# A change to a kernel

A Trainium2 kernel in Tile for eight cores. Each change is traced through the code before it is run; then its result is given, and at the end why.

## The inputs

From the reference program:

~~~python
kernel_name = 'mk_hybrid_d1_jaxref_r8_09f96b'
~~~

The reference program's inputs, by name, type and shape, before any split over the cores:

~~~text
L0_attn_a_x: bfloat16 [4, 256, 256]
L0_attn_a_w_dq: bfloat16 [192, 256]
L0_attn_a_w_uq: bfloat16 [256, 192]
L0_attn_a_w_dkv: bfloat16 [64, 256]
L0_attn_a_w_uk: bfloat16 [256, 64]
L0_attn_a_w_uv: bfloat16 [256, 64]
L0_attn_a_w_qr: bfloat16 [1024, 192]
L0_attn_a_w_kr: bfloat16 [1024, 256]
L0_attn_a_w_out: bfloat16 [256, 256]
L0_attn_b_Wq: bfloat16 [256, 256]
L0_attn_b_Wk: bfloat16 [256, 64]
L0_attn_b_Wv: bfloat16 [256, 64]
L0_attn_b_Wo: bfloat16 [256, 256]
L0_ffn_router_w: bfloat16 [8, 256]
L0_ffn_Wg: bfloat16 [8, 688, 256]
L0_ffn_Wu: bfloat16 [8, 688, 256]
L0_ffn_Wd: bfloat16 [8, 256, 688]
~~~

## The kernel

This version passes the check below. Parts that the changes do not touch are left out, as marked.

~~~python
import ml_dtypes
import numpy as np
import concourse.bass as bass
import concourse.tile as tile
from concourse import mybir
BF = mybir.dt.bfloat16
F32 = mybir.dt.float32
ACTF = mybir.ActivationFunctionType
ALU = mybir.AluOpType
AX = mybir.AxisListType
NEG = -1.0e30
P = 128
CAP = 64
def input_shard_spec():
    return {"L0_attn_a_x": (("core_a", "core_b"), None, None)}
def _tables():
    k = np.arange(P)
    tri = (k[None, :] >= k[:, None]).astype(np.float64)
    ident = np.eye(P)
    rot = np.zeros((P, P))
    for h in range(2):
        for d in range(32):
            rot[h * 64 + d + 32, h * 64 + d] = -1.0
            rot[h * 64 + d, h * 64 + d + 32] = 1.0
    inv = 1.0 / 10000.0 ** (np.arange(0, 64, 2) / 64.0)
    fr = np.arange(256)[:, None] * inv[None, :]
    cos = np.concatenate([np.cos(fr)] * 4, axis=1).T
    sin = np.concatenate([np.sin(fr)] * 4, axis=1).T
    iota = np.tile(np.arange(1, CAP + 1.0)[None, :], (P, 1))
    const = np.concatenate([ident, rot, tri, cos, sin, iota], axis=1)
    madd = np.concatenate([np.zeros((P, P)), np.where(tri.T > 0, 0.0, NEG), np.full((P, P), NEG)], axis=1)
    invb = 1.0 / 10000.0 ** (np.arange(4) / 4.0)
    fb = np.arange(256)[:, None] * invb[None, :]
    cb = np.repeat(np.cos(fb), 2, axis=1)
    sb = np.repeat(np.sin(fb), 2, axis=1)
    sb[:, 0::2] *= -1.0
    hv = np.repeat(np.arange(2.0), P)[:, None]
    rb = np.concatenate([cb, sb, hv], axis=1).reshape(2, P, 17).transpose(1, 0, 2).reshape(P, 34)
    return const, madd, rb
def kernel(tc: tile.TileContext, ins: dict, outs: list) -> None:
    nc = tc.nc
    bf = ml_dtypes.bfloat16
    E = mybir.EngineType
    const_n, madd_n, rb_n = _tables()
    c_const = nc.inline_tensor(const_n.astype(bf), name="c_const")
    c_madd = nc.inline_tensor(madd_n.astype(bf), name="c_madd")
    c_rb = nc.inline_tensor(rb_n.astype(np.float32), name="c_rb")
    x = ins["L0_attn_a_x"][:, :, :].flatten_outer_dims()
    W = {k.replace("L0_", ""): (v[:, :] if len(v.shape) == 2 else v[:, :, :]) for k, v in ins.items()}
    from contextlib import ExitStack
    with ExitStack() as es:
        cp = es.enter_context(tc.sbuf_pool(name="cp", bufs=1))
        wk = es.enter_context(tc.sbuf_pool(name="wk", bufs=2))
        pu = es.enter_context(tc.psum_pool(name="pu", bufs=3))
        psm = es.enter_context(tc.psum_pool(name="psm", bufs=2))
        def U(name):
            return pu.tile([P, 2, 512], F32, name=name, tag="u")
        def S(shape, name, dt=F32):
            return psm.tile(shape, dt, name=name, tag="s")
        def sb(shape, name, dt=BF):
            return cp.tile(shape, dt, name=name)
        es.enter_context(tc.manual_schedule(engines={E.PE, E.Activation, E.DVE, E.Pool}))
        xt = sb([P, 2, 256], "xt")
        nc.sync.dma_start(out=xt[:], in_=x.rearrange("(b p) c -> p b c", p=128))
        const = sb([P, 896 + CAP], "const")
        nc.scalar.dma_start(out=const[:, 0:128], in_=c_const[:, 0:128])
        ident = const[:, 0:128]
        rotp = const[:, 128:256]
        tri = const[:, 256:384]
        rope = const[:, 384:896].rearrange("p (a t) -> p a t", a=2)
# ... lines 71 to 89 left out
        cqT = sb([P, 2, 128], "cqT")
        nc.gpsimd.memset(cqT[0:64, 1, :], 0.0)
        ckvT = sb([65, 256], "ckvT")
        nc.gpsimd.memset(ckvT[64:65, :], 1.0)
        wuk_p = sb([65, 2, 2, 4, 16], "wuk_p")
        nc.gpsimd.memset(wuk_p[64:65], 0.0)
        wuv_x = sb([65, 16, 17], "wuv_x")
        nc.gpsimd.memset(wuv_x[:, :, 16:17], 0.0)
        nc.gpsimd.memset(wuv_x[64:65], 0.0)
        nc.gpsimd.memset(wuv_x[64:65, :, 16:17], 1.0)
        qn = sb([P, 2, 4, 4, 32], "qn")
        kn = sb([P, 2, 8, 32], "kn")
        vb = sb([P, 2, 8, 9], "vb")
        junk = sb([P, 2], "junk")
        nc.scalar.activation(junk[:, 0:1], ones[:], ACTF.Exp)
        vpid = nc.vector.partition_id()
        half = nc.vector.snap(vpid % 2)
        peer = nc.vector.snap(
            nc.s_assert_within(
                vpid + 1 - (vpid % 2) * 2,
                0,
                7,
                skip_runtime_bounds_check_because="vpid is 0..7 and its pair differs in bit 0",
            )
        )
        h128 = half * 128
        m128 = 128 - half * 128
        zeros = sb([P, 512], "zeros")
        nc.vector.memset(zeros[:], 0.0)
        wuq_p = sb([P, 2, 8, 2, 64], "wuq_p")
        nc.vector.memset(wuq_p[:], 0.0)
        wd5n = sb([P, 8, 2, 128], "wd5n")
        nc.vector.memset(wd5n[:, :, :, 0:80], 0.0)
# ... lines 123 to 129 left out
        for e0 in (0, 4):
# ... lines 131 to 134 left out
            for i in range(0, 4, step):
                rs_ = slice((e0 + i) * 256, (e0 + i + step) * 256)
                nc.sync.dma_start_transpose(out=wdA[:, :, rs_], in_=Wd2[rs_, 0:640])
        wg = [wgA[:, :, e * 688 : (e + 1) * 688] for e in range(8)]
        wu = [wuA[:, :, e * 688 : (e + 1) * 688] for e in range(8)]
        wd = [wdA[:, :, e * 256 : (e + 1) * 256] for e in range(8)]
        wqkv = sb([P, 2, 384], "wqkv")
        wob = sb([P, 2, 256], "wob")
        nc.sync.dma_start(out=wqkv[:, :, 256:320], in_=W["attn_b_Wk"].rearrange("(k p) c -> p k c", p=128))
        nc.sync.dma_start(out=wqkv[:, :, 320:384], in_=W["attn_b_Wv"].rearrange("(k p) c -> p k c", p=128))
        nc.sync.dma_start(out=wqkv[:, :, 0:256], in_=W["attn_b_Wq"].rearrange("(k p) c -> p k c", p=128))
        nc.sync.dma_start(out=wob[:], in_=W["attn_b_Wo"].rearrange("(k p) c -> p k c", p=128))
        madd = sb([P, 384], "madd")
        nc.sync.dma_start(out=madd[:], in_=c_madd[:, :])
        def warm(n, cols=512):
            u = U("warm")
            for _ in range(n):
                nc.tensor.matmul(u[:, 0, 0:cols], zeros[:, 0:128], zeros[:, 0:cols], start=True, stop=True)
        def layernorm(src, dst, n, nm):
            st = wk.tile([P, 2, 6], F32, name="st", tag="st")
            mv = wk.tile([P, 2, 2], F32, name="mv", tag="mv")
            rs = wk.tile([P, 2], F32, name="rs", tag="rs")
            for i in range(n):
                nc.vector.bn_stats(out=st[:, i, :], in_=src[:, i, :])
                nc.vector.bn_aggr(out=mv[:, i, :], in_=st[:, i, :])
            nc.vector.tensor_scalar(rs[:, 0:n], mv[:, 0:n, 1], 1e-5, None, op0=ALU.add)
            nc.gpsimd.tensor_tensor(rs[:, 0:n], rs[:, 0:n], mhalf[:, 0:n], op=ALU.pow)
            for i in range(n):
                nc.vector.tensor_scalar(
                    dst[:, i, :], src[:, i, :], mv[:, i, 0:1], rs[:, i : i + 1], op0=ALU.subtract, op1=ALU.mult
                )
        def softmax_ok(ok, o, nh, hd):
            nc.vector.tensor_scalar(ok, o[:, :, hd], 1e30, None, op0=ALU.is_le)
            nc.vector.scalar_tensor_tensor(ok, o[:, :, hd], 1e-20, ok, op0=ALU.is_ge, op1=ALU.mult)
        def not_all(ok, nh, nm):
            cnt = S([1, nh], "cnt")
            nc.tensor.matmul(cnt[:], ones[:], ok, start=True, stop=True)
            cs = wk.tile([1, 1], F32, name="cs", tag="cs")
            nc.vector.tensor_reduce(out=cs[:], in_=cnt[:], axis=AX.X, op=ALU.add)
            fl = sb([1, 1], "fl" + nm, mybir.dt.int32)
            nc.vector.tensor_scalar(fl[:], cs[:], nh * 128 - 0.5, None, op0=ALU.is_lt)
            return fl
        def load_flag(fl, engines=mybir.ALL_ENGINES):
            return nc.values_load(
                fl[0:1, 0:1],
                engines=engines,
                min_val=0,
                max_val=1,
                skip_runtime_bounds_check_because="a comparison gives 0 or 1",
            )
        def finish_attn(o, nh, hd, wT, xin, xout, ok=None):
            rc = wk.tile([P, nh], F32, name="rc", tag="rc")
            nc.vector.reciprocal(rc[:], o[:, :, hd])
            on = wk.tile([P, 256], BF, name="on", tag="on")
            nc.vector.tensor_tensor(
                on[:].rearrange("p (h d) -> p h d", d=hd),
                o[:, :, 0:hd],
                rc[:].unsqueeze(2).to_broadcast([P, nh, hd]),
                op=ALU.mult,
            )
            oT = wk.tile([P, 2, 128], BF, name="oT", tag="oT")
            if ok is not None:
                warm(2)
            t = U("tp")
            tv = t[:].rearrange("p a b -> p (a b)").bitcast(BF)[:, 0:256].rearrange("p (k t) -> p k t", k=2)
            for k in range(2):
                nc.tensor.transpose(tv[:, k, :], on[:, k * 128 : (k + 1) * 128], ident)
            nc.scalar.copy(oT[:], tv)
            if ok is not None:
                softmax_ok(ok, o, nh, hd)
                warm(1)
            y = U("y")[:, 0, 0:256]
            for k in range(2):
                nc.tensor.matmul(y, oT[:, k, :], wT[:, k, :], start=(k == 0), stop=(k == 1))
            nc.vector.tensor_tensor(xout, y, xin, op=ALU.add)
        def slow_head(s, scale, masks, vals, out):
            sm = wk.tile([P, 256], F32, name="sm", tag="sm")
            for b in range(2):
                bs = slice(b * 128, (b + 1) * 128)
                nc.vector.tensor_tensor(sm[:, bs], s[:, bs], masks[b], op=ALU.add)
            nm = wk.tile([P, 2], F32, name="nm", tag="nm")
            nc.vector.tensor_reduce(out=nm[:, 0:1], in_=sm[:], axis=AX.X, op=ALU.max, negate=True)
            nc.vector.tensor_scalar(nm[:, 1:2], nm[:, 0:1], scale, None, op0=ALU.mult)
            p = wk.tile([P, 2, 128], BF, name="p2", tag="p2")
            nc.scalar.activation(p[:].rearrange("p b t -> p (b t)"), sm[:], ACTF.Exp, bias=nm[:, 1:2], scale=scale)
            t = S([P, 2, 128], "tp2", BF)
            for b in range(2):
                nc.tensor.transpose(t[:, b, :], p[:, b, :], ident)
            pT = wk.tile([P, 2, 128], BF, name="pT2", tag="pT2")
            nc.vector.tensor_copy(pT[:], t[:])
            for b in range(2):
                nc.tensor.matmul(out, pT[:, b, :], vals[b], start=(b == 0), stop=(b == 1))
        wdT = sb([P, 2, 256], "wdT")
        xn = sb([P, 2, 256], "xn")
        xnT = sb([P, 2, 256], "xnT")
        xoT = sb([P, 2, 128], "xoT")
# ... lines 231 to 238 left out
        SC_A = float(1.0 / np.sqrt(80.0))
        pts = []
        def keys_mm(hf):
            u = U("k")
            uv = u[:].rearrange("p b (c t) -> p (b c) t", c=2)
            for i in range(4):
                c = hf * 4 + i
                for k in range(2):
                    nc.tensor.matmul(
                        uv[:, i, :], wkrT[:, k, c * 128 : (c + 1) * 128], xnT[:, k, :], start=(k == 0), stop=(k == 1)
                    )
            return uv
        def keys_out(hf, uv):
            for b in range(2):
                c0 = hf * 4 + b * 2
                nc.scalar.copy(km[:, c0 : c0 + 2, :], uv[:, 2 * b : 2 * b + 2, :])
        def keys_rope(hf):
            for b in range(2):
                c0 = hf * 4 + b * 2
                for a in range(2):
                    nc.vector.tensor_tensor(
                        kk[:, a, c0 : c0 + 2, :],
                        km[:, c0 : c0 + 2, :],
                        rope[:, a, :].unsqueeze(1).to_broadcast([P, 2, 256]),
                        op=ALU.mult,
                    )
        def queries_rope(b):
            for a in range(2):
                nc.vector.tensor_tensor(
                    qt[:, a, 4 * b : 4 * b + 4, :],
                    qm[:, 4 * b : 4 * b + 4, :],
                    rope[:, a, bass.ds(h128, 128)].unsqueeze(1).to_broadcast([P, 4, 128]),
                    op=ALU.mult,
                )
        def queries_turn(b):
            cs = slice(4 * b, 4 * b + 4)
            for a, rm, u, copy in (
                (0, rotp, U("qq")[:, 0, :], nc.vector.tensor_copy),
                (1, rotm[:], S([P, 512], "qq1")[:], nc.scalar.copy),
            ):
                nc.tensor.matmul(u, ident, qt[:, a, cs, :].rearrange("p c t -> p (c t)"), start=True, stop=False)
                nc.tensor.matmul(u, rm, qt[:, 1 - a, cs, :].rearrange("p c t -> p (c t)"), start=False, stop=True)
                copy(qq[:, a, cs, :], u.rearrange("p (c t) -> p c t", c=4))
        def content_queries(b, copy):
            u = U("qc")
            uv = u[:, 0, :].rearrange("p (c t) -> p c t", c=4)
            for i in range(4):
                for k in range(2):
                    nc.tensor.matmul(
                        uv[:, i, :],
                        wuq_p[:, k, 4 * b + i, :, :].rearrange("p g d -> p (g d)"),
                        cqT[:, k, :],
                        start=(k == 0),
                        stop=(k == 1),
                    )
            copy(qc[:, 4 * b : 4 * b + 4, :], uv)
        def mla_parts(c):
            return (
                (kk[:, 0, c, :], qq[:, 0, c, :]),
                (kk[:, 1, c, :], qq[:, 1, c, :]),
                (kc[:, c // 4, :], qc[:, c, :]),
            )
        def mla_mask(j):
            nc.vector.tensor_tensor(
                pts[j][:], pts[j][:], mmul[:, bass.ds(m128, 256)].unsqueeze(1).to_broadcast([P, 4, 256]), op=ALU.mult
            )
        def mla_scores_T(j, mask=True):
            u = U("st")
            for cc in range(2):
                for b in range(2):
                    col = (cc * 2 + b) * 128
                    for pi, (kp, qp) in enumerate(mla_parts(2 * j + cc)):
                        for hh in range(2):
                            rr = slice(64 * hh, 64 * hh + 64)
                            nc.tensor.matmul(
                                u[:, hh, col : col + 128],
                                kp[rr, b * 128 : (b + 1) * 128],
                                qp[rr, :],
                                start=(cc == 0 and b == 0 and pi == 0),
                                stop=(cc == 1 and b == 1 and pi == 2),
                            )
            pt = wk.tile([P, 4, 256], BF, name="pt", tag="pt", bufs=3)
            nc.scalar.activation(
                pt[:].rearrange("p a t -> p (a t)"), u[:].rearrange("p a t -> p (a t)"), ACTF.Exp, scale=SC_A
            )
            pts.append(pt)
            if mask:
                mla_mask(j)
        def mla_pv(j):
            for hh in range(2):
                for cc in range(2):
                    h = 4 * j + 2 * cc + hh
                    for b in range(2):
                        nc.tensor.matmul(
                            o[:, h, :],
                            pts[j][:, hh * 2 + cc, b * 128 : (b + 1) * 128],
                            va[:, b, h, :],
                            start=(b == 0),
                            stop=(b == 1),
                        )
        warm(6)
        t = S([P, 2, 256], "tp", BF)
        for k in range(2):
            for b in range(2):
                nc.tensor.transpose(
                    t[:, k, b * 96 : b * 96 + 96], wdq_n[:, b, k * 128 : (k + 1) * 128], ident[0:96, 0:96]
                )
            nc.tensor.transpose(t[:, k, 192:256], wdkv_n[:, k * 128 : (k + 1) * 128], ident[0:64, 0:64])
        warm(2)
        layernorm(xt, xn, 2, "a")
        wuk_n = sb([P, 2, 64], "wuk_n")
        nc.gpsimd.dma_start(out=wuk_n[:], in_=W["attn_a_w_uk"].rearrange("(b p) c -> p b c", p=128))
        wuv_n = sb([P, 2, 64], "wuv_n")
        nc.gpsimd.dma_start(out=wuv_n[:], in_=W["attn_a_w_uv"].rearrange("(b p) c -> p b c", p=128))
        rw_n = sb([8, 256], "rw_n")
        nc.gpsimd.dma_start(out=rw_n[:], in_=W["ffn_router_w"][:, :])
        rb = sb([P, 2, 17], "rb", F32)
        nc.gpsimd.dma_start(out=rb[:].rearrange("p a t -> p (a t)"), in_=c_rb[:, :])
        nc.gpsimd.dma_start(
            out=wd5n[:, :, :, 80:128], in_=W["ffn_Wd"].rearrange("e (b p) i -> p e b i", p=128)[:, :, :, 640:688]
        )
        nc.gpsimd.memset(qn[:], 0.0)
        nc.gpsimd.memset(kn[:], 0.0)
        nc.scalar.copy(wdT[:], t[:])
        t = S([P, 2, 2, 128], "tp", BF)
        for b in range(2):
            for k in range(2):
                nc.tensor.transpose(t[:, k, b, :], xn[:, b, k * 128 : (k + 1) * 128], ident)
        nc.scalar.copy(xnT[:], t[:].rearrange("p k b t -> p k (b t)"))
        nc.vector.tensor_copy(xoT[:], xnT[:, :, bass.ds(h128, 128)])
        rotm = sb([P, 128], "rotm")
        nc.vector.tensor_scalar(rotm[:], rotp, -1.0, None, op0=ALU.mult)
        mmul = sb([P, 384], "mmul")
        nc.vector.memset(mmul[:, 0:128], 1.0)
        nc.vector.tensor_copy(mmul[:, 128:256], tri)
        nc.vector.memset(mmul[:, 256:384], 0.0)
        warm(2)
        uk0 = keys_mm(0)
        t = S([P, 2, 128], "cq")
        for c in range(2):
            for k in range(2):
                nc.tensor.matmul(
                    t[:, c, :], wdT[:, k, c * 64 : c * 64 + 128], xoT[:, k, :], start=(k == 0), stop=(k == 1)
                )
        nc.vector.tensor_copy(cqT[:, 0, :], t[:, 0, :])
# ... lines 384 to 423 left out
        for s_ in range(2):
            nc.tensor.matmul(
                t[:, s_, :], wuk_p[:, s_, :, :, :].rearrange("p g a d -> p (g a d)"), ckvT[:], start=True, stop=True
            )
        nc.vector.tensor_copy(kc[:], t[:])
        content_queries(0, nc.scalar.copy)
        mla_scores_T(0, False)
        keys_rope(1)
        u = U("va")
        for b in range(2):
            nc.tensor.matmul(
                u[:, b, 0:272],
                ckvT[:, b * 128 : (b + 1) * 128],
                wuv_x[:].rearrange("p h d -> p (h d)"),
                start=True,
                stop=True,
            )
        nc.vector.tensor_copy(va[:].rearrange("p b h d -> p b (h d)"), u[:, :, 0:272])
# ... lines 442 to 446 left out
        mla_scores_T(2)
        mla_pv(0)
        mla_scores_T(3)
        mla_pv(1)
        mla_pv(2)
        mla_pv(3)
        xown = xt[:, bass.ds(half, 1), :].rearrange("p o c -> p (o c)")
        x1 = sb([P, 1, 256], "x1", F32)
        rwT = sb([P, 2, 8], "rwT")
        t = S([P, 2, 8], "tp", BF)
        for k in range(2):
            nc.tensor.transpose(t[:, k, :], rw_n[:, k * 128 : (k + 1) * 128], ident[0:8, 0:8])
        nc.scalar.copy(rwT[:], t[:])
        ok1 = sb([P, 24], "ok1")
        finish_attn(o, 16, 16, woT, xown, x1[:, 0, :], ok1[:, 0:16])
        def slow_mla():
            masks = [madd[:, bass.ds(m128 + b * 128, 128)] for b in range(2)]
            o2 = U("o2")[:, 0, 0:272].rearrange("p (h d) -> p h d", d=17)
            for s_ in range(2):
                with tc.For_i(0, 4, 1) as ci:
                    cd = bass.ds(ci + 4 * s_, 1)
                    qs = wk.tile([P, 3, 128], BF, name="qs", tag="qs")
                    ks = wk.tile([P, 2, 256], BF, name="ks", tag="ks")
                    for a in range(2):
                        nc.vector.tensor_copy(qs[:, a, :], qq[:, a, cd, :].rearrange("p o t -> p (o t)"))
                        nc.vector.tensor_copy(ks[:, a, :], kk[:, a, cd, :].rearrange("p o t -> p (o t)"))
                    nc.vector.tensor_copy(qs[:, 2, :], qc[:, cd, :].rearrange("p o t -> p (o t)"))
                    for hh in range(2):
                        rr = slice(64 * hh, 64 * hh + 64)
                        hd = bass.ds(ci * 2 + (8 * s_ + hh), 1)
                        s = U("s2")[:, 0, 0:256]
                        for a in range(3):
                            kp = ks[rr, a, :] if a < 2 else kc[rr, s_, :]
                            nc.tensor.matmul(s, qs[rr, a, :], kp, start=(a == 0), stop=(a == 2))
                        slow_head(
                            s,
                            SC_A,
                            masks,
                            [va[:, b, hd, :].rearrange("p o d -> p (o d)") for b in range(2)],
                            o2[:, hd, :].rearrange("p o d -> p (o d)"),
                        )
            finish_attn(o2, 16, 16, woT, xown, x1[:, 0, :])
        def center_T(xin, fast=True):
            st = wk.tile([P, 6], F32, name="st1", tag="st1")
            mv = wk.tile([P, 2], F32, name="mv1", tag="mv1")
            rs = wk.tile([P, 1], F32, name="rs1", tag="rs1")
            nc.vector.bn_stats(out=st[:], in_=xin[:, 0, :])
            nc.vector.bn_aggr(out=mv[:], in_=st[:])
            xc = wk.tile([P, 256], BF, name="xc", tag="xc")
            nc.vector.tensor_scalar(xc[:], xin[:, 0, :], mv[:, 0:1], None, op0=ALU.subtract)
            nc.gpsimd.tensor_scalar(rs[:], mv[:, 1:2], 1e-5, None, op0=ALU.add)
            nc.gpsimd.tensor_tensor(rs[:], rs[:], mhalf[:, 0:1], op=ALU.pow)
            xT = wk.tile([P, 2, 128], BF, name="xT", tag="xT")
            t = S([P, 2, 128], "tp", BF)
            for k in range(2):
                nc.tensor.transpose(t[:, k, :], xc[:, k * 128 : (k + 1) * 128], ident)
            if fast:
                warm(1)
            nc.vector.tensor_copy(xT[:], t[:])
            return xc, xT, rs
        def gates(lg, m8, sel, rs, nb, cm):
            nc.vector.tensor_tensor(nb[:], nb[:], rs[:], op=ALU.mult)
            th = wk.tile([P, 8], F32, name="th", tag="th")
            nc.scalar.activation(th[:], lg[:], ACTF.Tanh, bias=nb[:, 0:1], scale=rs[:, 0:1])
            nc.vector.tensor_scalar(th[:], th[:], 1.0, 0.5, op0=ALU.add, op1=ALU.mult)
            nc.vector.tensor_tensor(cm[:], th[:], sel[:], op=ALU.mult)
        def slow_moe(xin, acc):
# ... lines 514 to 517 left out
            xn1 = wk.tile([P, 256], BF, name="xn1", tag="xn1")
            nc.vector.tensor_scalar(xn1[:], xc[:], rs[:, 0:1], None, op0=ALU.mult)
            m8 = wk.tile([P, 8], F32, name="m8", tag="m8")
            nc.vector.max(m8[:], lg[:])
            sel = wk.tile([P, 8], BF, name="sel", tag="sel")
            nc.vector.tensor_scalar(sel[:], lg[:], m8[:, 1:2], None, op0=ALU.is_ge)
            nb = wk.tile([P, 1], F32, name="nb", tag="nb")
            nc.vector.tensor_scalar(nb[:], m8[:, 0:1], m8[:, 1:2], -0.5, op0=ALU.add, op1=ALU.mult)
            cm = wk.tile([P, 8], F32, name="cms", tag="cms")
            gates(lg, m8, sel, rs, nb, cm)
            xnT1 = wk.tile([P, 2, 128], BF, name="xnT1", tag="oT")
# ... lines 529 to 532 left out
            accf = wk.tile([P, 256], F32, name="accf", tag="sm")
            nc.vector.tensor_copy(accf[:], xin[:, 0, :])
            with tc.For_i(0, 8, 1) as ei:
                hd = []
                for hf in range(2):
# ... lines 538 to 550 left out
                    sg = wk.tile([P, 384], BF, name="sg", tag="sg")
                    nc.scalar.activation(sg[:], u[:, 0, 0:384], ACTF.Silu)
                    h = wk.tile([P, 6, CAP], BF, name="h", tag="h", bufs=7)
# ... lines 554 to 566 left out
                ysc = wk.tile([P, 256], F32, name="ysc", tag="ysc")
# ... lines 568 to 570 left out
        def moe(xin, acc, nm, ok, nh, slow_attention):
# ... lines 572 to 590 left out
            xn1 = wk.tile([P, 256], BF, name="xn1", tag="xn1")
            nc.vector.tensor_scalar(xn1[:], xc[:], rs[:, 0:1], None, op0=ALU.mult)
            m8 = wk.tile([P, 8], F32, name="m8", tag="m8")
            nc.vector.max(m8[:], lg[:])
            sel = wk.tile([P, 8], BF, name="sel", tag="sel")
# ... lines 596 to 599 left out
            nb = wk.tile([P, 1], F32, name="nb", tag="nb")
            nc.vector.tensor_scalar(nb[:], m8[:, 0:1], m8[:, 1:2], -0.5, op0=ALU.add, op1=ALU.mult)
            posm = wk.tile([P, 8], BF, name="posm", tag="posm")
            nc.vector.tensor_tensor(posm[:], pos[:], sel[:], op=ALU.mult)
            G = wk.tile([P, 8, CAP], BF, name="G", tag="G")
            xg = wk.tile([P, 8, 2, CAP], BF, name="xg", tag="xg")
            groups = ((0, 2), (2, 3), (5, 3))
            def one_hot(e0, n):
                nc.vector.tensor_tensor(
                    G[:, e0 : e0 + n, :],
                    iota.unsqueeze(1).to_broadcast([P, n, CAP]),
                    posm[:, e0 : e0 + n].unsqueeze(2).to_broadcast([P, n, CAP]),
                    op=ALU.is_equal,
                )
            def gather(e0, n):
                u = S([P, 2, n, CAP], "xg")
                for k in range(2):
                    nc.tensor.matmul(
                        u[:, k, :, :].rearrange("p e s -> p (e s)"),
                        xn1[:, k * 128 : (k + 1) * 128],
                        G[:, e0 : e0 + n, :].rearrange("p e s -> p (e s)"),
                        start=True,
                        stop=True,
                    )
                nc.scalar.copy(xg[:, e0 : e0 + n, :, :].rearrange("p e k s -> p k e s"), u[:])
            hs = {}
            ys = {}
            def gate_up(e, c_lo, c_hi, uu):
# ... lines 628 to 639 left out
                sg = wk.tile([P, n * CAP], BF, name="sg", tag="sg")
                nc.scalar.activation(sg[:], uu[:, 0, 0 : n * CAP], ACTF.Silu)
                h = wk.tile([P, n, CAP], BF, name="h", tag="h", bufs=7)
# ... lines 643 to 647 left out
            def down(p2, y):
                for c in range(6):
                    for i in range(2):
                        e = 2 * p2 + i
                        rhs = wd[e][:, c, :] if c < 5 else wd5[:, e, :]
                        nc.tensor.matmul(y[64 * i : 64 * i + 64, :], hs[e, c], rhs, start=(c == 0), stop=(c == 5))
                yb = wk.tile([P, 256], BF, name="yb", tag="yb")
                nc.scalar.copy(yb[:], y)
                ys[p2] = yb
            def combine(p2):
                nc.tensor.matmul(out, CT[:, p2, :], ys[p2][:], start=(p2 == 0), stop=(p2 == 3))
# ... lines 659 to 663 left out
            cm = wk.tile([P, 8], F32, name="cm", tag="cm")
            gates(lg, m8, sel, rs, nb, cm)
            nc.vector.tensor_scalar(ok[:, nh : nh + 8], posm[:], CAP + 0.5, None, op0=ALU.is_le)
            GC = wk.tile([P, 8, CAP], BF, name="GC", tag="GC")
# ... lines 668 to 675 left out
            CT = wk.tile([P, 4, 128], BF, name="CT", tag="CT")
# ... lines 677 to 700 left out
        moe(x1, x2, "m1", ok1, 16, slow_mla)
        nc.scalar.activation(junk[:, 1:2], x2[:, 0, 0:1], ACTF.Exp)
        kvo = sb([P, 136], "kvo")
        vo = kvo[:, 64:136].rearrange("p (h d) -> p h d", d=9)
        nc.vector.memset(vo[:, :, 8:9], 1.0)
        kva = sb([P, 8, 136], "kva")
        KT = sb([P, 2, 2, 128], "KT")
        qT = sb([P, 2, 4, 128], "qT")
        SC_B = float(1.0 / np.sqrt(8.0))
        rbh = rb[:, bass.ds(half, 1), :].rearrange("p o t -> p (o t)")
        halfcol = rbh[:, 16:17]
        def rope_b(src, n, nm):
            t1 = wk.tile([P, n, 8], F32, name="t1" + nm, tag="t1" + nm)
            tt = wk.tile([P, n, 4, 2], F32, name="tt" + nm, tag="tt" + nm)
            nc.vector.tensor_tensor(
                t1[:],
                src.rearrange("p (h d) -> p h d", d=8),
                ropeb[:, 0:8].unsqueeze(1).to_broadcast([P, n, 8]),
                op=ALU.mult,
            )
            qv4 = src.rearrange("p (h d two) -> p h d two", d=4, two=2)
            sv = ropeb[:, 8:16].rearrange("p (d two) -> p d two", two=2)
            for par in range(2):
                nc.vector.tensor_tensor(
                    tt[:, :, :, par],
                    qv4[:, :, :, 1 - par],
                    sv[:, :, par].unsqueeze(1).to_broadcast([P, n, 4]),
                    op=ALU.mult,
                )
            return t1[:], tt[:].rearrange("p h d two -> p h (d two)")
        def keys_T(b, copy):
            t = S([P, 2, 128], "tp", BF)
            for hf in range(2):
                nc.tensor.transpose(
                    t[:, hf, :], kn[:, b, hf * 4 : hf * 4 + 4, :].rearrange("p a b -> p (a b)"), ident
                )
            copy(KT[:, :, b, :], t[:])
        def queries_T(hf, copy):
            t1, tt = rope_b(q[:, hf * 128 : hf * 128 + 128], 16, "q")
            nc.vector.tensor_tensor(
                qn[:, hf, :, :, 0:8].rearrange("p j r d -> p r j d"),
                t1.rearrange("p (r j) d -> p r j d", j=4),
                tt.rearrange("p (r j) d -> p r j d", j=4),
                op=ALU.add,
            )
            t = S([P, 4, 128], "tp", BF)
            for j in range(4):
                nc.tensor.transpose(t[:, j, :], qn[:, hf, j, :, :].rearrange("p a b -> p (a b)"), ident)
            copy(qT[:, hf, :, :], t[:])
        units = [(b, hf, p2) for b in range(2) for hf in range(2) for p2 in range(2)]
        pts = {}
        def scores_T(n):
            b, hf, p2 = units[n]
            u = U("st")
            for i in range(2):
                r = 2 * p2 + i
                rr = slice(32 * r, 32 * r + 32)
                nc.tensor.matmul(
                    u[:, i, :],
                    KT[rr, hf, b, :],
                    qT[rr, hf, :, :].rearrange("p j t -> p (j t)"),
                    start=True,
                    stop=True,
                )
            pt = wk.tile([P, 8, 128], BF, name="pt", tag="pt", bufs=3)
            nc.scalar.activation(
                pt[:].rearrange("p a t -> p (a t)"), u[:].rearrange("p a t -> p (a t)"), ACTF.Exp, scale=SC_B
            )
            pts[n] = pt
        def mask_T(n):
            nc.vector.tensor_tensor(pts[n][:], pts[n][:], tri.unsqueeze(1).to_broadcast([P, 8, 128]), op=ALU.mult)
        def weigh(n):
            b, hf, p2 = units[n]
            for i in range(2):
                g = hf * 4 + 2 * p2 + i
                for j in range(4):
                    nc.tensor.matmul(
                        ob[:, g * 4 + j, :],
                        pts[n][:, i * 4 + j, :],
                        vb[:, b, g, :],
                        start=(n == 0 and i == 0 and j == 0),
                        stop=(n == 7 and i == 1 and j == 3),
                    )
        _, xT, rs = center_T(x2)
        kp = S([P, 64], "kp")
        for k in range(2):
            nc.tensor.matmul(kp[:], xT[:, k, :], wqkv[:, k, 256:320], start=(k == 0), stop=(k == 1))
        vp = S([P, 64], "vp")
        for k in range(2):
# ... lines 790 to 793 left out
        ropeb = wk.tile([P, 16], F32, name="ropeb", tag="ropeb")
        nc.vector.tensor_scalar(ropeb[:], rbh[:, 0:16], rs[:, 0:1], None, op0=ALU.mult)
        nc.scalar.mul(vo[:, :, 0:8], vp[:].rearrange("p (h d) -> p h d", d=8), rs[:, 0:1])
        t1, tt = rope_b(kp[:], 8, "k")
        nc.vector.tensor_tensor(kvo[:, 0:64].rearrange("p (h d) -> p h d", d=8), t1, tt, op=ALU.add)
        with tc.collective(replica_groups=[list(range(8))], shared_outs=[kva[:]], sems=1) as cc:
            (recv,) = cc.sems
            inc = cc.remote_dma_broadcast_einops(kva[:], kvo[:], remote_sem=recv, repeat="R p f -> S p R f")
            cc.wait_inc(recv, inc, acquire=[kva[:]])
        nc.vector.tensor_tensor(kn[:, 0, :, 0:8], t1, tt, op=ALU.add)
        keys_T(0, nc.scalar.copy)
        queries_T(0, nc.scalar.copy)
        ob = S([P, 32, 9], "ob")
        scores_T(0)
        scores_T(1)
        queries_T(1, nc.vector.tensor_copy)
        nc.vector.tensor_copy(vb[:, 0, :, :], vo)
        scores_T(2)
        scores_T(3)
        mask_T(0)
        weigh(0)
        kvp = kva[:, bass.ds(peer, 1), :].rearrange("p o f -> p (o f)")
        nc.vector.tensor_copy(kn[:, 1, :, 0:8], kvp[:, 0:64].rearrange("p (h d) -> p h d", d=8))
        keys_T(1, nc.vector.tensor_copy)
        nc.vector.tensor_tensor(
            vb[:, 1, :, :],
            kvp[:, 64:136].rearrange("p (h d) -> p h d", d=9),
            halfcol.unsqueeze(1).to_broadcast([P, 8, 9]),
            op=ALU.mult,
        )
        mask_T(1)
        scores_T(4)
        weigh(1)
        mask_T(2)
        scores_T(5)
        weigh(2)
# ... lines 830 to 835 left out
        weigh(6)
        weigh(7)
        x3 = sb([P, 1, 256], "x3", F32)
        ok2 = sb([P, 40], "ok2")
        finish_attn(ob, 32, 8, wob, x2[:, 0, :], x3[:, 0, :], ok2[:, 0:32])
        def slow_gqa():
            masks = [madd[:, 128:256], madd[:, bass.ds(256 - half * 256, 128)]]
            o2 = U("o2")[:, 0, 0:288].rearrange("p (h d) -> p h d", d=9)
            with tc.For_i(0, 4, 1) as j:
                qs = wk.tile([P, 2, 128], BF, name="qs2", tag="qs2")
                for hf in range(2):
                    nc.vector.tensor_copy(qs[:, hf, :], qT[:, hf, bass.ds(j, 1), :].rearrange("p o t -> p (o t)"))
                for g in range(8):
                    rr = slice(32 * (g % 4), 32 * (g % 4) + 32)
                    s = U("s2")[:, 0, 0:256]
                    nc.tensor.matmul(
                        s,
                        qs[rr, g // 4, :],
                        KT[rr, g // 4, :, :].rearrange("p b t -> p (b t)"),
                        start=True,
                        stop=True,
                    )
                    slow_head(
                        s,
                        SC_B,
                        masks,
                        [vb[:, b, g, :] for b in range(2)],
                        o2[:, bass.ds(j + 4 * g, 1), :].rearrange("p o d -> p (o d)"),
                    )
            finish_attn(o2, 32, 8, wob, x2[:, 0, :], x3[:, 0, :])
        yo = sb([P, 1, 256], "yo")
        moe(x3, yo, "m2", ok2, 32, slow_gqa)
        ya = [sb([64, 8, 256], f"ya{i}") for i in range(2)]
        ov = outs[0][:, :, :].flatten_outer_dims().rearrange("(r p) f -> p r f", p=128)
        with tc.collective(replica_groups=[list(range(8))], shared_outs=[ya[0][:], ya[1][:]], sems=2) as cc:
            for i in range(2):
                inc = cc.remote_dma_broadcast_einops(
                    ya[i][:], yo[64 * i : 64 * i + 64, 0, :], remote_sem=cc.sems[i], repeat="R p f -> S p R f"
                )
            for i in range(2):
                cc.wait_inc(cc.sems[i], inc, acquire=[ya[i][:]])
        for i in range(2):
            nc.sync.dma_start(out=ov[64 * i : 64 * i + 64, :, :], in_=ya[i][:])
~~~

## The check

Each version is built for the chip and then run in the instruction-level simulator with its race detector on. The run must end, and the outputs must be finite and agree with the reference within bounds. A version can fail by a data race, a semaphore race, a deadlock, NaN or inf, wrong values, a read of memory that it has not written, or a refusal by the build. The simulator fills memory that was never written with NaN and refuses most reads of bytes that still belong to an earlier tile. Tile gives a tile its slot at its first write; tiles of one tag take their slots in the order in which the code first writes them, while other ready work may be reordered; a deadlock over slots is found when the kernel is built.

## Change 1, to the kernel above

~~~diff
--- before.py
+++ after.py
@@ -28,22 +28,25 @@
     sin = np.concatenate([np.sin(fr)] * 4, axis=1).T
     iota = np.tile(np.arange(1, CAP + 1.0)[None, :], (P, 1))
     const = np.concatenate([ident, rot, tri, cos, sin, iota], axis=1)
-    madd = np.concatenate([np.zeros((P, P)), np.where(tri.T > 0, 0.0, NEG), np.full((P, P), NEG)], axis=1)
     invb = 1.0 / 10000.0 ** (np.arange(4) / 4.0)
-    fb = np.arange(256)[:, None] * invb[None, :]
-    cb = np.repeat(np.cos(fb), 2, axis=1)
-    sb = np.repeat(np.sin(fb), 2, axis=1)
-    sb[:, 0::2] *= -1.0
-    hv = np.repeat(np.arange(2.0), P)[:, None]
-    rb = np.concatenate([cb, sb, hv], axis=1).reshape(2, P, 17).transpose(1, 0, 2).reshape(P, 34)
-    return const, madd, rb
+    rb = np.zeros((P, 2, 20))
+    for half in range(2):
+        top = k < 64
+        fb = (k + 128 * (top == bool(half)))[:, None] * invb[None, :]
+        rb[:, half, 0:8] = np.repeat(np.cos(fb), 2, axis=1)
+        rb[:, half, 8:16] = np.repeat(np.sin(fb), 2, axis=1)
+        rb[:, half, 8:16:2] *= -1.0
+        rb[:, half, 16] = top * half
+        rb[:, half, 17] = 1 - top * half
+        rb[:, half, 18] = NEG * top * (1 - half)
+        rb[:, half, 19] = NEG if half else NEG * top
+    return const, rb.reshape(P, 40)
 def kernel(tc: tile.TileContext, ins: dict, outs: list) -> None:
     nc = tc.nc
     bf = ml_dtypes.bfloat16
     E = mybir.EngineType
-    const_n, madd_n, rb_n = _tables()
+    const_n, rb_n = _tables()
     c_const = nc.inline_tensor(const_n.astype(bf), name="c_const")
-    c_madd = nc.inline_tensor(madd_n.astype(bf), name="c_madd")
     c_rb = nc.inline_tensor(rb_n.astype(np.float32), name="c_rb")
     x = ins["L0_attn_a_x"][:, :, :].flatten_outer_dims()
     W = {k.replace("L0_", ""): (v[:, :] if len(v.shape) == 2 else v[:, :, :]) for k, v in ins.items()}
@@ -99,7 +102,7 @@
         nc.gpsimd.memset(wuv_x[64:65, :, 16:17], 1.0)
         qn = sb([P, 2, 4, 4, 32], "qn")
         kn = sb([P, 2, 8, 32], "kn")
-        vb = sb([P, 2, 8, 9], "vb")
+        vb = sb([P, 3, 8, 9], "vb")
         junk = sb([P, 2], "junk")
         nc.scalar.activation(junk[:, 0:1], ones[:], ACTF.Exp)
         vpid = nc.vector.partition_id()
@@ -112,8 +115,8 @@
                 skip_runtime_bounds_check_because="vpid is 0..7 and its pair differs in bit 0",
             )
         )
-        h128 = half * 128
-        m128 = 128 - half * 128
+        qa = bass.ds(half * 128, 64)
+        qb = bass.ds(192 - half * 128, 64)
         zeros = sb([P, 512], "zeros")
         nc.vector.memset(zeros[:], 0.0)
         wuq_p = sb([P, 2, 8, 2, 64], "wuq_p")
@@ -144,8 +147,6 @@
         nc.sync.dma_start(out=wqkv[:, :, 320:384], in_=W["attn_b_Wv"].rearrange("(k p) c -> p k c", p=128))
         nc.sync.dma_start(out=wqkv[:, :, 0:256], in_=W["attn_b_Wq"].rearrange("(k p) c -> p k c", p=128))
         nc.sync.dma_start(out=wob[:], in_=W["attn_b_Wo"].rearrange("(k p) c -> p k c", p=128))
-        madd = sb([P, 384], "madd")
-        nc.sync.dma_start(out=madd[:], in_=c_madd[:, :])
         def warm(n, cols=512):
             u = U("warm")
             for _ in range(n):
@@ -172,7 +173,7 @@
             cs = wk.tile([1, 1], F32, name="cs", tag="cs")
             nc.vector.tensor_reduce(out=cs[:], in_=cnt[:], axis=AX.X, op=ALU.add)
             fl = sb([1, 1], "fl" + nm, mybir.dt.int32)
-            nc.vector.tensor_scalar(fl[:], cs[:], nh * 128 - 0.5, None, op0=ALU.is_lt)
+            nc.vector.tensor_scalar(fl[:], cs[:], nh * 128 - 0.5, None, op0=ALU.is_ge)
             return fl
         def load_flag(fl, engines=mybir.ALL_ENGINES):
             return nc.values_load(
@@ -207,6 +208,15 @@
             for k in range(2):
                 nc.tensor.matmul(y, oT[:, k, :], wT[:, k, :], start=(k == 0), stop=(k == 1))
             nc.vector.tensor_tensor(xout, y, xin, op=ALU.add)
+        def additive(m, n):
+            ms = wk.tile([P, n, 128], BF, name="ms", tag="ms")
+            nc.vector.tensor_copy(ms[:].rearrange("p b t -> p (b t)"), m)
+            t = S([P, n, 128], "tp2", BF)
+            for b in range(n):
+                nc.tensor.transpose(t[:, b, :], ms[:, b, :], ident)
+            ma = wk.tile([P, 2, 128], F32, name="ma", tag="ma")
+            nc.vector.tensor_scalar(ma[:, 0:n, :], t[:], -1.0, -NEG, op0=ALU.add, op1=ALU.mult)
+            return [ma[:, b, :] for b in range(2)]
         def slow_head(s, scale, masks, vals, out):
             sm = wk.tile([P, 256], F32, name="sm", tag="sm")
             for b in range(2):
@@ -267,7 +277,7 @@
                 nc.vector.tensor_tensor(
                     qt[:, a, 4 * b : 4 * b + 4, :],
                     qm[:, 4 * b : 4 * b + 4, :],
-                    rope[:, a, bass.ds(h128, 128)].unsqueeze(1).to_broadcast([P, 4, 128]),
+                    ropeq[:, a, :].unsqueeze(1).to_broadcast([P, 4, 128]),
                     op=ALU.mult,
                 )
         def queries_turn(b):
@@ -300,7 +310,7 @@
             )
         def mla_mask(j):
             nc.vector.tensor_tensor(
-                pts[j][:], pts[j][:], mmul[:, bass.ds(m128, 256)].unsqueeze(1).to_broadcast([P, 4, 256]), op=ALU.mult
+                pts[j][:], pts[j][:], zmask[:, bass.ds(half * 256, 256)].unsqueeze(1).to_broadcast([P, 4, 256]), op=ALU.mult
             )
         def mla_scores_T(j, mask=True):
             u = U("st")
@@ -352,7 +362,7 @@
         nc.gpsimd.dma_start(out=wuv_n[:], in_=W["attn_a_w_uv"].rearrange("(b p) c -> p b c", p=128))
         rw_n = sb([8, 256], "rw_n")
         nc.gpsimd.dma_start(out=rw_n[:], in_=W["ffn_router_w"][:, :])
-        rb = sb([P, 2, 17], "rb", F32)
+        rb = sb([P, 2, 20], "rb", F32)
         nc.gpsimd.dma_start(out=rb[:].rearrange("p a t -> p (a t)"), in_=c_rb[:, :])
         nc.gpsimd.dma_start(
             out=wd5n[:, :, :, 80:128], in_=W["ffn_Wd"].rearrange("e (b p) i -> p e b i", p=128)[:, :, :, 640:688]
@@ -365,13 +375,13 @@
             for k in range(2):
                 nc.tensor.transpose(t[:, k, b, :], xn[:, b, k * 128 : (k + 1) * 128], ident)
         nc.scalar.copy(xnT[:], t[:].rearrange("p k b t -> p k (b t)"))
-        nc.vector.tensor_copy(xoT[:], xnT[:, :, bass.ds(h128, 128)])
+        nc.vector.tensor_copy(xoT[:, :, 0:64], xnT[:, :, qa])
+        nc.vector.tensor_copy(xoT[:, :, 64:128], xnT[:, :, qb])
+        ropeq = sb([P, 2, 128], "ropeq")
+        nc.vector.tensor_copy(ropeq[:, :, 0:64], rope[:, :, qa])
+        nc.vector.tensor_copy(ropeq[:, :, 64:128], rope[:, :, qb])
         rotm = sb([P, 128], "rotm")
         nc.vector.tensor_scalar(rotm[:], rotp, -1.0, None, op0=ALU.mult)
-        mmul = sb([P, 384], "mmul")
-        nc.vector.memset(mmul[:, 0:128], 1.0)
-        nc.vector.tensor_copy(mmul[:, 128:256], tri)
-        nc.vector.memset(mmul[:, 256:384], 0.0)
         warm(2)
         uk0 = keys_mm(0)
         t = S([P, 2, 128], "cq")
@@ -428,6 +438,20 @@
         nc.vector.tensor_copy(kc[:], t[:])
         content_queries(0, nc.scalar.copy)
         mla_scores_T(0, False)
+        tri0, tri1 = tri[:, 0:64], tri[:, 64:128]
+        zmask = sb([P, 512], "zmask")
+        for c, v in enumerate((tri0, 1.0, 0.0, tri1, 1.0, tri1, tri0, 0.0)):
+            cs = slice(c * 64, c * 64 + 64)
+            if isinstance(v, float):
+                nc.gpsimd.memset(zmask[:, cs], v)
+            else:
+                nc.gpsimd.tensor_copy(zmask[:, cs], v)
+        ymask = sb([P, 256], "ymask")
+        nc.gpsimd.tensor_copy(ymask[:, 0:128], tri)
+        nc.gpsimd.tensor_copy(ymask[0:64, 128:192], tri[0:64, 0:64])
+        nc.gpsimd.memset(ymask[64:128, 128:192], 1.0)
+        nc.gpsimd.memset(ymask[0:64, 192:256], 0.0)
+        nc.gpsimd.tensor_copy(ymask[64:128, 192:256], tri[64:128, 64:128])
         keys_rope(1)
         u = U("va")
         for b in range(2):
@@ -450,7 +474,13 @@
         mla_pv(1)
         mla_pv(2)
         mla_pv(3)
-        xown = xt[:, bass.ds(half, 1), :].rearrange("p o c -> p (o c)")
+        psel = sb([P, P], "psel")
+        nc.vector.tensor_copy(psel[:, 0:64], ident[:, 0:64])
+        nc.vector.tensor_copy(psel[:, 64:128], ident[:, bass.ds(64 - half * 64, 64)])
+        xot = sb([P, 256], "xot")
+        nc.vector.tensor_copy(xot[0:64], xt[0:64, bass.ds(half, 1), :].rearrange("p o c -> p (o c)"))
+        nc.vector.tensor_copy(xot[64:128], xt[64:128, bass.ds(1 - half, 1), :].rearrange("p o c -> p (o c)"))
+        xown = xot[:]
         x1 = sb([P, 1, 256], "x1", F32)
         rwT = sb([P, 2, 8], "rwT")
         t = S([P, 2, 8], "tp", BF)
@@ -460,7 +490,7 @@
         ok1 = sb([P, 24], "ok1")
         finish_attn(o, 16, 16, woT, xown, x1[:, 0, :], ok1[:, 0:16])
         def slow_mla():
-            masks = [madd[:, bass.ds(m128 + b * 128, 128)] for b in range(2)]
+            masks = additive(zmask[:, bass.ds(half * 256, 256)], 2)
             o2 = U("o2")[:, 0, 0:272].rearrange("p (h d) -> p h d", d=17)
             for s_ in range(2):
                 with tc.For_i(0, 4, 1) as ci:
@@ -708,7 +738,8 @@
         qT = sb([P, 2, 4, 128], "qT")
         SC_B = float(1.0 / np.sqrt(8.0))
         rbh = rb[:, bass.ds(half, 1), :].rearrange("p o t -> p (o t)")
-        halfcol = rbh[:, 16:17]
+        qTu = sb([P, 2, 4, 64], "qTu")
+        vpn = sb([P, 72], "vpn")
         def rope_b(src, n, nm):
             t1 = wk.tile([P, n, 8], F32, name="t1" + nm, tag="t1" + nm)
             tt = wk.tile([P, n, 4, 2], F32, name="tt" + nm, tag="tt" + nm)
@@ -728,11 +759,15 @@
                     op=ALU.mult,
                 )
             return t1[:], tt[:].rearrange("p h d two -> p h (d two)")
-        def keys_T(b, copy):
-            t = S([P, 2, 128], "tp", BF)
+        def keys_T(b, sel, copy):
+            t = S([P, 2, 128], "tk")
             for hf in range(2):
-                nc.tensor.transpose(
-                    t[:, hf, :], kn[:, b, hf * 4 : hf * 4 + 4, :].rearrange("p a b -> p (a b)"), ident
+                nc.tensor.matmul(
+                    t[:, hf, :],
+                    kn[:, b, hf * 4 : hf * 4 + 4, :].rearrange("p a b -> p (a b)"),
+                    sel,
+                    start=True,
+                    stop=True,
                 )
             copy(KT[:, :, b, :], t[:])
         def queries_T(hf, copy):
@@ -755,32 +790,56 @@
             for i in range(2):
                 r = 2 * p2 + i
                 rr = slice(32 * r, 32 * r + 32)
+                if b == 0:
+                    nc.tensor.matmul(
+                        u[:, i, :],
+                        KT[rr, hf, 0, :],
+                        qT[rr, hf, :, :].rearrange("p j t -> p (j t)"),
+                        start=True,
+                        stop=True,
+                    )
+                    continue
+                cs = slice(i * 256, i * 256 + 256)
                 nc.tensor.matmul(
-                    u[:, i, :],
-                    KT[rr, hf, b, :],
-                    qT[rr, hf, :, :].rearrange("p j t -> p (j t)"),
+                    u[0:64, 0, cs],
+                    KT[rr, hf, 1, 0:64],
+                    qTu[rr, hf, :, :].rearrange("p j t -> p (j t)"),
                     start=True,
                     stop=True,
                 )
-            pt = wk.tile([P, 8, 128], BF, name="pt", tag="pt", bufs=3)
+                nc.tensor.matmul(u[64:128, 0, cs], KT[rr, hf, 1, 64:128], qT[rr, hf, :, 64:128], start=True, stop=True)
+            w = 128 if b == 0 else 64
+            pt = wk.tile([P, 8, w], BF, name=f"pt{b}", tag=f"pt{b}", bufs=3)
             nc.scalar.activation(
-                pt[:].rearrange("p a t -> p (a t)"), u[:].rearrange("p a t -> p (a t)"), ACTF.Exp, scale=SC_B
+                pt[:].rearrange("p a t -> p (a t)"),
+                u[:].rearrange("p a t -> p (a t)")[:, 0 : 8 * w],
+                ACTF.Exp,
+                scale=SC_B,
             )
             pts[n] = pt
         def mask_T(n):
-            nc.vector.tensor_tensor(pts[n][:], pts[n][:], tri.unsqueeze(1).to_broadcast([P, 8, 128]), op=ALU.mult)
+            nc.vector.tensor_tensor(
+                pts[n][:], pts[n][:], ymask[:, bass.ds(half * 128, 128)].unsqueeze(1).to_broadcast([P, 8, 128]), op=ALU.mult
+            )
         def weigh(n):
             b, hf, p2 = units[n]
             for i in range(2):
                 g = hf * 4 + 2 * p2 + i
                 for j in range(4):
-                    nc.tensor.matmul(
-                        ob[:, g * 4 + j, :],
-                        pts[n][:, i * 4 + j, :],
-                        vb[:, b, g, :],
-                        start=(n == 0 and i == 0 and j == 0),
-                        stop=(n == 7 and i == 1 and j == 3),
-                    )
+                    lhsT = pts[n][:, i * 4 + j, :]
+                    if b == 0:
+                        nc.tensor.matmul(
+                            ob[:, g * 4 + j, :], lhsT, vb[:, 0, g, :], start=(n == 0 and i == 0 and j == 0), stop=False
+                        )
+                    else:
+                        for c in range(2):
+                            nc.tensor.matmul(
+                                ob[64 * c : 64 * c + 64, g * 4 + j, :],
+                                lhsT,
+                                vb[:, 1 + c, g, :],
+                                start=False,
+                                stop=(n == 7 and i == 1 and j == 3),
+                            )
         _, xT, rs = center_T(x2)
         kp = S([P, 64], "kp")
         for k in range(2):
@@ -801,7 +860,7 @@
             inc = cc.remote_dma_broadcast_einops(kva[:], kvo[:], remote_sem=recv, repeat="R p f -> S p R f")
             cc.wait_inc(recv, inc, acquire=[kva[:]])
         nc.vector.tensor_tensor(kn[:, 0, :, 0:8], t1, tt, op=ALU.add)
-        keys_T(0, nc.scalar.copy)
+        keys_T(0, ident, nc.scalar.copy)
         queries_T(0, nc.scalar.copy)
         ob = S([P, 32, 9], "ob")
         scores_T(0)
@@ -814,13 +873,16 @@
         weigh(0)
         kvp = kva[:, bass.ds(peer, 1), :].rearrange("p o f -> p (o f)")
         nc.vector.tensor_copy(kn[:, 1, :, 0:8], kvp[:, 0:64].rearrange("p (h d) -> p h d", d=8))
-        keys_T(1, nc.vector.tensor_copy)
-        nc.vector.tensor_tensor(
-            vb[:, 1, :, :],
-            kvp[:, 64:136].rearrange("p (h d) -> p h d", d=9),
-            halfcol.unsqueeze(1).to_broadcast([P, 8, 9]),
-            op=ALU.mult,
-        )
+        keys_T(1, psel[:], nc.vector.tensor_copy)
+        for hf in range(2):
+            nc.vector.tensor_copy(qTu[:, hf, :, :], qT[:, hf, :, bass.ds(64 - half * 64, 64)])
+        nc.vector.tensor_copy(vpn[:], kvp[:, 64:136])
+        vx = S([P, 72], "vx")
+        nc.tensor.matmul(vx[:], psel[:], vpn[:], start=True, stop=True)
+        for c in range(2):
+            nc.vector.tensor_scalar(
+                vb[:, 1 + c, :, :].rearrange("p h d -> p (h d)"), vx[:], rbh[:, 16 + c : 17 + c], None, op0=ALU.mult
+            )
         mask_T(1)
         scores_T(4)
         weigh(1)
@@ -839,7 +901,13 @@
         ok2 = sb([P, 40], "ok2")
         finish_attn(ob, 32, 8, wob, x2[:, 0, :], x3[:, 0, :], ok2[:, 0:32])
         def slow_gqa():
-            masks = [madd[:, 128:256], madd[:, bass.ds(256 - half * 256, 128)]]
+            masks = additive(ymask[:, bass.ds(half * 128, 128)], 1)
+            for b in range(2):
+                nc.vector.tensor_copy(
+                    masks[1][:, b * 64 : b * 64 + 64], rbh[:, 18 + b : 19 + b].to_broadcast([P, 64])
+                )
+            vx = wk.tile([P, 8, 9], BF, name="vxs", tag="vxs")
+            nc.vector.tensor_tensor(vx[:], vb[:, 1, :, :], vb[:, 2, :, :], op=ALU.add)
             o2 = U("o2")[:, 0, 0:288].rearrange("p (h d) -> p h d", d=9)
             with tc.For_i(0, 4, 1) as j:
                 qs = wk.tile([P, 2, 128], BF, name="qs2", tag="qs2")
@@ -859,7 +927,7 @@
                         s,
                         SC_B,
                         masks,
-                        [vb[:, b, g, :] for b in range(2)],
+                        [vb[:, 0, g, :], vx[:, g, :]],
                         o2[:, bass.ds(j + 4 * g, 1), :].rearrange("p o d -> p (o d)"),
                     )
             finish_attn(o2, 32, 8, wob, x2[:, 0, :], x3[:, 0, :])
@@ -874,5 +942,8 @@
                 )
             for i in range(2):
                 cc.wait_inc(cc.sems[i], inc, acquire=[ya[i][:]])
-        for i in range(2):
-            nc.sync.dma_start(out=ov[64 * i : 64 * i + 64, :, :], in_=ya[i][:])
+        nc.sync.dma_start(out=ov[0:64, :, :], in_=ya[0][:])
+        ow = ov.rearrange("p (b h) f -> p b h f", h=2)
+        yw = ya[1][:].rearrange("p (b h) f -> p b h f", h=2)
+        for h in range(2):
+            nc.sync.dma_start(out=ow[64:128, :, h, :], in_=yw[:, :, 1 - h, :])
~~~

### Trace

1. The diff, in order.
- `_tables`: `madd` goes; `rb` becomes `[P, 2, 20]` with rope angles for a split token assignment and four selector columns (16 to 19).
- `vb` gets three blocks. `h128` and `m128` give way to slices `qa` and `qb`. The `madd` tile and its load go.
- `not_all`: `is_lt` becomes `is_ge`.
- New `additive`: tags `ms` and `ma`, and an S tile `tp2`.
- `xoT` and the new `ropeq` are built in two halves; `mmul` goes; `zmask` and `ymask` are written on GpSimd; `psel` and `xot` on Vector.
- `keys_T` becomes a matmul against a selector into S `tk`. New `qTu`, `vpn` and S `vx`.
- `scores_T`: for b == 1, four matmuls with 64 output partitions into `u[.., 0, cs]`; tags `pt0` and `pt1`.
- `mask_T` uses `ymask`; `weigh` splits b == 1 in two column halves; `slow_gqa` builds its masks; the output DMAs are permuted.

2. Token assignment. Half 0 takes `qa` = tokens 0..63 and `qb` = 192..255; half 1 takes 128..191 and 64..127. `xot[0:64]` reads `xt[0:64, half]`, tokens 0.. or 128..; `xot[64:128]` reads block `1 - half`, tokens 192.. or 64... The angles use `k + 128 * (top == bool(half))`: half 0 gives top +0 and bottom +128; half 1 the reverse. All three agree.

3. `zmask`. Half 0 gets (tri0, 1, 0, tri1): key block 0 against queries 0..63 triangular, against 192..255 all; block 1 none, then triangular. Half 1 gets (1, tri1, tri0, 0), right for 128..191 and 64..127. Every 64-column slice of the 512 is written. The first use is on Vector after the GpSimd writes in code order, and Tile carries that dependency. The masks are correct.

4. `ymask`. Half 1 needs bottom keys (64..127) fully visible to top queries, and top keys hidden from bottom queries: `ymask[64:128, 128:192]` = 1 and `ymask[0:64, 192:256]` = 0. The two diagonal blocks copy `tri`. All four quadrants of columns 128..255 are written.

5. The peer's block. `psel` maps columns 64..127 to peer rows 64..127 for half 0 and to rows 0..63 again for half 1. Half 0: bottom queries see all 128 peer keys; `vb[:, 1]` is scaled by 0 and `vb[:, 2]` by 1. Half 1: partitions 0..63 pair top keys with top queries and count only in `vb[:, 1]`; partitions 64..127 pair the duplicated keys with bottom queries and count only in `vb[:, 2]`. The values are as required.

6. `weigh` for b == 1: does the split break the accumulation in `ob`? The only `start=True` is at n = 0, i = 0, j = 0 with 128 output partitions, clearing the bank on all four quadrants. Later writes to `ob[0:64]` and `ob[64:128]` have `start=False` and K = 128. Columns were set by n = 0..3, so n = 4..7 add. The two c writes are column tiles of one full row span, which may share a bank.

7. `scores_T` for b == 1: which row tiles write which bank? Unit n = 4 has b = 1, hf = 0, p2 = 0.
- i = 0: r = 0, rr = 0..31, `cs` = 0..255. Writes `u[0:64, 0, 0:256]` and `u[64:128, 0, 0:256]`.
- i = 1: r = 1, rr = 32..63, `cs` = 256..511. Writes `u[0:64, 0, 256:512]` and `u[64:128, 0, 256:512]`.

`u` is `[P, 2, 512]` F32, 2 KiB per index of the second dimension, so index 0 is exactly one bank and all four matmuls write it. The operands start at partition 0 for i = 0 and at 32 for i = 1, so these are different row tiles, K = 32. The first matmul of i = 0 and the first of i = 1 both write quadrants 0 and 1 of that bank.

8. Does anything order those two? They are on one queue with a single other matmul between them, on another column tile. The Trainium skill's TensorE page says matmuls in different row groups run concurrently, starting about 4 ns apart, while each streams 256 columns (at least 107 ns), so the two overlap. The PSUM page states that different row tiles may not access one bank at the same time, that software must order them, and that two such writes of one tiling mode into one bank × quadrant raise the collision error. Tile gives two TensorE instructions queue order only, which does not suffice across row tiles. No wait or other-engine step lies between i = 0 and i = 1. The old lines wrote `u[:, i, :]`, one bank for each i; b == 0 still does.

9. Middle and last units: n = 5 has p2 = 1, rr = 64..95 then 96..127, again bank 0. n = 7 is the same with hf = 1. So every b == 1 unit carries the conflict, on all eight cores.

10. The other row-split matmuls: `mla_scores_T` writes `u[:, hh, ...]`, one bank per row half, `slow_mla` takes a new U tile per `hh`, and `slow_gqa` takes a new U tile per g. Those stay apart.

11. PSUM slots: `ob` holds one S slot from `weigh(0)`. `tk` is written next and freed by the `KT` copy; `vx` follows and is freed by its two multiplies. PE and Vector meet these in the same order, so no cycle appears.

12. `is_ge` raises the flag when all counts are good, which would send ordinary inputs through the slow path if the flag still selects it; the use is in left-out lines. `additive` gives (t - 1)·1e30, that is 0 or -1e30. In `slow_gqa`, block 1 takes columns 18 and 19: half 0 hides both from top queries, half 1 hides only columns 64..127. `vx` is the sum of both blocks, the whole peer value. These hold; slow_moe is partly left out.

13. Space: `pt`, `pt0` and `pt1` hold 6, 6 and 3 KiB where 6 KiB stood; the masks add a few KiB. The total cannot be formed from the printed lines.

14. Output: `ov[0:64]` takes `ya[0]`. `ow[64:128, :, h]` takes rank 2b + 1 - h, so half 0's bottom rows land in block 2b + 1. That is right.

15. Weighing: the value algebra holds, and the slow path's hidden parts give no finding. The bank conflict in step 8 recurs in every b == 1 unit and precedes the second slow path. The expected first failure is two unordered TensorE writes to one PSUM bank, reported as a race.

Verdict before the run: it fails with a data race (chance of passing: 8 in 100).

### Result

The version failed with a data race.

~~~text
concourse.bass_interp.WorkerRaceCondition: Worker process crashed during simulation: 1 (exit code 1), 2 (exit code 1), 3 (exit code 1), 4 (exit code 1), 5 (exit code 1), 6 (exit code 1), 7 (exit code 1)
Worker 1 raised bass_rust.PsumBankConflict: PSUM bank conflict (core 0): PE WRITE(st_1323) and the earlier PE WRITE(st_1323) both use PSUM bank 4, partitions 0-31, and nothing orders them: the earlier instruction is PE instruction #1828 and engine PE is only synchronized with PE instructions through #1824. PSUM collision: two Tensor Engine matmuls from different row tiles (stationary operands at SBUF partitions 0 and 32, tiling mode 32x64) write the same PSUM bank quadrant (partitions 0-63 and 0-63) without ordering. The PE array runs different row tiles of one tiling mode concurrently; on trn [cut]
Prior Instruction I-1324 :  PE Matmult wait:S[Activation_88]>=66 out=[dt.float32@st_1323_set:[[1024, 64], [1, 256]]] in=[dt.bfloat16@qTu_1209_set:[[512, 32], [1, 256]], dt.bfloat16@KT_1207_set+128:[[512, 32], [1, 64]]] start_tensor_calc=True stop_tensor_calc=True tile_size=(32, 64) tile_position=(0, 0) ldweights=False  layer=timed_kernel
Current Instruction I-1326 :  PE Matmult out=[dt.float32@st_1323_set+256:[[1024, 64], [1, 256]]] in=[dt.bfloat16@qTu_1209_set+16384:[[512, 32], [1, 256]], dt.bfloat16@KT_1207_set+16512:[[512, 32], [1, 64]]] start_tensor_calc=True stop_tensor_calc=True tile_size=(32, 64) tile_position=(32, 0) ldweights=False  layer=timed_kernel
Prior Instruction Traceback:
File "kernel.py", line 887, in kernel
scores_T(4)
File "kernel.py", line 803, in scores_T
nc.tensor.matmul(
~~~

## Trying a fix

Steps 7 and 8 found it: I-1324 (`st_1323_set`, row tile 0) and I-1326 (`st_1323_set+256`, row tile 32) both write PSUM bank 4, partitions 0-63, unordered; the message is cut after that. Each `i` needs its own bank, and the exponential must read both.

~~~diff
--- before.py
+++ after.py
@@ -800,7 +800,6 @@
                     )
                     continue
-                cs = slice(i * 256, i * 256 + 256)
                 nc.tensor.matmul(
-                    u[0:64, 0, cs],
+                    u[0:64, i, 0:256],
                     KT[rr, hf, 1, 0:64],
                     qTu[rr, hf, :, :].rearrange("p j t -> p (j t)"),
@@ -808,10 +807,12 @@
                     stop=True,
                 )
-                nc.tensor.matmul(u[64:128, 0, cs], KT[rr, hf, 1, 64:128], qT[rr, hf, :, 64:128], start=True, stop=True)
+                nc.tensor.matmul(
+                    u[64:128, i, 0:256], KT[rr, hf, 1, 64:128], qT[rr, hf, :, 64:128], start=True, stop=True
+                )
             w = 128 if b == 0 else 64
             pt = wk.tile([P, 8, w], BF, name=f"pt{b}", tag=f"pt{b}", bufs=3)
             nc.scalar.activation(
-                pt[:].rearrange("p a t -> p (a t)"),
-                u[:].rearrange("p a t -> p (a t)")[:, 0 : 8 * w],
+                pt[:].rearrange("p (i j) t -> p i (j t)", i=2),
+                u[:, :, 0 : 4 * w],
                 ACTF.Exp,
                 scale=SC_B,
~~~

Each row tile now has its own bank, and the two column tiles of one `i` write different quadrants. The activation reads 4 * w columns of each bank, all written, and fills `pt` in the old head order. No space is added, since `u` already spans two banks. The `is_ge` flag remains: it likely sends good inputs through the slow paths, whose printed masks hold but whose left-out parts are unchecked. `weigh` on two column halves is another untried part. Chance of passing: 77 in 100.

The patched version passed the check.

The run confirms that one bank per row tile cures the fault; the patched version was not run on a chip. No order is added. The patch gives up only the packing of both values of `i` into one bank, and `u` held two banks already. The forecast's word on which path `is_ge` selects rests on left-out lines, and this run does not settle it. No other printed place shows the slip.

## Why change 1 failed

The rule that decides the case is in the Trainium skill's PSUM page: different row tiles may not write one bank × quadrant at the same time, and software must order them; queue order is not enough. Before the change, `u[:, i, :]` gave each row tile its own bank. Two column tiles of one row tile may still share a bank.

The fault is one of the chip too: that page measured error 1004 for such writes at four or more fp32 columns, and here there are 256. This kernel on a chip: not run.

The trace in hindsight. The trace's verdict was right; steps 7 and 8 decided it.

Step 12 is false in "the whole peer value": that holds for half 0. For half 1 `psel` takes peer rows 0..63 twice, so `vx` lacks the peer's bottom rows. Column 19 hides the copy, so nothing breaks.

Step 6 rested on left-out lines for the place of `weigh(3)`, step 12 for the use of the flag. The patched version keeps `is_ge`, the `weigh` split, the masks and the output permutation, so on the tested inputs none of them fails the check. Which path those inputs take is not printed, so the other path stays open.

To carry over. When matmuls whose operands start at different partition groups (different row tiles) write PSUM, work out from the byte offsets and the partitions of their outputs which bank and quadrants each writes. Two of one tiling mode that share a bank × quadrant need a real order between them; disjoint columns and queue order do not separate them. One bank per row tile, as here, is the simple way to need no order.
